# A change to a kernel

A Trainium2 kernel in Tile for eight cores. Each change is traced through the code before it is run; then its result is given, and at the end why.

## The inputs

From the reference program:

~~~python
kernel_name = 'mk_adaln_d1_jaxref_r8_dc4506'
_drawn_inputs = setup_float32
def setup_float32(seed: int=0):
    np.random.seed(seed)
    _w = jnp.asarray
    def _L0_attn_setup():
        import jax, jax.numpy as jnp
        import numpy as np
        HEADS = 16
        KV_HEADS = 4
        DIM_HEAD = 128
        DIM = 256
        ROPE_BASE = 10000.0
        def rotate_half(t):
            t1, t2 = jnp.split(t, 2, axis=-1)
            return jnp.concatenate((-t2, t1), axis=-1)
        def apply_rotary(t, cos, sin):
            return t * cos + rotate_half(t) * sin
        key = jax.random.key(0)
        ks = jax.random.split(key, 6)
        b, n = (4, 128)
        s = 1.0 / np.sqrt(DIM)
        x = jax.random.normal(ks[0], (b, n, DIM), dtype=jnp.float32)
        Wq = jax.random.normal(ks[1], (DIM, HEADS * DIM_HEAD), dtype=jnp.float32) * s
        Wk = jax.random.normal(ks[2], (DIM, KV_HEADS * DIM_HEAD), dtype=jnp.float32) * s
        Wv = jax.random.normal(ks[3], (DIM, KV_HEADS * DIM_HEAD), dtype=jnp.float32) * s
        Wo = jax.random.normal(ks[4], (HEADS * DIM_HEAD, DIM), dtype=jnp.float32) * s
        head_scale = 1.0 + 0.02 * jax.random.normal(ks[5], (1, HEADS, 1, 1), dtype=jnp.float32)
        return {'x': x, 'Wq': Wq, 'Wk': Wk, 'Wv': Wv, 'Wo': Wo, 'head_scale': head_scale}
    _L0_attn_in = _L0_attn_setup()
    def _L0_ffn_setup():
        import jax, jax.numpy as jnp
        import numpy as np
        TOP_K = 4
        key = jax.random.key(0)
        ks = jax.random.split(key, 5)
        H, I, E = (256, 96, 32)
        s = 0.02
        return {'hidden_states': jax.random.normal(ks[0], (1, 128, H), jnp.float32), 'router_w': jax.random.normal(ks[1], (E, H), jnp.float32) * s, 'gate_w': jax.random.normal(ks[2], (E, I, H), jnp.float32) * s, 'up_w': jax.random.normal(ks[3], (E, I, H), jnp.float32) * s, 'down_w': jax.random.normal(ks[4], (E, H, I), jnp.float32) * s}
    _L0_ffn_in = _L0_ffn_setup()
    _L0_c = _w((lambda *s: np.random.randn(*s).astype(np.float32) * 0.05)(4, 256))
    _L0_wmod = _w((lambda *s: np.random.randn(*s).astype(np.float32) * 0.05)(256, 6 * 256) * 256 ** (-0.5))
    _d = {'L0_attn_x': _L0_attn_in['x'], 'L0_attn_Wq': _L0_attn_in['Wq'], 'L0_attn_Wk': _L0_attn_in['Wk'], 'L0_attn_Wv': _L0_attn_in['Wv'], 'L0_attn_Wo': _L0_attn_in['Wo'], 'L0_attn_head_scale': _L0_attn_in['head_scale'], 'L0_ffn_router_w': _L0_ffn_in['router_w'], 'L0_ffn_gate_w': _L0_ffn_in['gate_w'], 'L0_ffn_up_w': _L0_ffn_in['up_w'], 'L0_ffn_down_w': _L0_ffn_in['down_w'], 'L0_c': _L0_c, 'L0_wmod': _L0_wmod}
    _x0 = _d['L0_attn_x']
    _d['L0_attn_x'] = jax.random.normal(jax.random.fold_in(jax.random.key(0), 1), (4, 1024, 256), dtype=_x0.dtype)
    del _x0
    return _d
def setup_float32(seed=0):
    import zlib
    import numpy as np
    out = dict(_drawn_inputs(seed))
    spreads = {}
    factors = {'L0_attn_head_scale': 8.0,
     'L0_ffn_router_w': 8.0,
     'L0_ffn_gate_w': 8.0,
     'L0_ffn_up_w': 8.0,
     'L0_ffn_down_w': 8.0}
    for name, (base, spread) in spreads.items():
        noise = np.random.default_rng([zlib.crc32(name.encode()), seed]).standard_normal(out[name].shape)
        drawn = base * np.exp(spread * noise) if base else spread * noise
        out[name] = jnp.asarray(drawn.astype(out[name].dtype))
    for name, factor in factors.items():
        out[name] = (out[name] * factor).astype(out[name].dtype)
    return out
def setup_inputs():
    return {k: jnp.asarray(v).astype(jnp.bfloat16) for k, v in setup_float32(0).items()}
~~~

## The kernel

This version passes the check below.

~~~python
import numpy as np
import ml_dtypes
import concourse.bass as bass
import concourse.tile as tile
from concourse import mybir
BF = mybir.dt.bfloat16
F32 = mybir.dt.float32
FH = mybir.dt.float16
ACTF = mybir.ActivationFunctionType
OP = mybir.AluOpType
GROUPS = [list(range(8))]
CORES = ("core_a", "core_b", "hbm")
def input_shard_spec():
    return {
        "L0_attn_x": (("core_a", "core_b"), None, None),
        "L0_c": (("core_a", "core_b"), None),
        "L0_ffn_gate_w": (CORES, None, None),
        "L0_ffn_up_w": (CORES, None, None),
        "L0_ffn_down_w": (CORES, None, None),
    }
def _consts():
    ident = np.eye(128, dtype=np.float32)
    k = np.arange(128)[:, None]
    q = np.arange(128)[None, :]
    tri = (k <= q).astype(np.float32)
    masks = np.stack([np.ones((128, 128), np.float32), tri, np.zeros((128, 128), np.float32)], axis=1)
    inv = 1.0 / 10000.0 ** (np.arange(0, 128, 2, dtype=np.float32) / 128.0)
    fr = np.arange(1024, dtype=np.float32)[None, :] * inv[:, None].astype(np.float32)
    cos = np.concatenate([np.cos(fr), np.cos(fr)], 0)
    sin = np.concatenate([np.sin(fr), -np.sin(fr)], 0)
    small = np.concatenate([ident, masks.reshape(128, 384)], 1)
    table = np.concatenate([ident, cos, sin], 1)
    return small.astype(ml_dtypes.bfloat16), table.astype(np.float16)
def kernel(tc, ins, outs):
    nc = tc.nc
    out = outs[0]
    x, c = ins["L0_attn_x"], ins["L0_c"]
    Wq, Wk, Wv, Wo = (ins["L0_attn_" + n] for n in ("Wq", "Wk", "Wv", "Wo"))
    hs, rw = ins["L0_attn_head_scale"], ins["L0_ffn_router_w"]
    gw, uw, dw, wmod = ins["L0_ffn_gate_w"], ins["L0_ffn_up_w"], ins["L0_ffn_down_w"], ins["L0_wmod"]
    V, S, P, T = nc.vector, nc.scalar, nc.gpsimd, nc.tensor
    small_np, table_np = _consts()
    small_d = nc.inline_tensor(small_np, name="small_consts")
    table_d = nc.inline_tensor(table_np, name="rope_table")
    half = V.partition_id() % 2
    from contextlib import ExitStack
    with ExitStack() as st:
        con = st.enter_context(tc.sbuf_pool(name="con", bufs=1))
        wk = st.enter_context(tc.sbuf_pool(name="wk", bufs=3))
        ps = st.enter_context(tc.psum_pool(name="ps", bufs=3))
        dr = st.enter_context(tc.tile_pool(name="dr", bufs=1, space=bass.MemoryType.DRAM))
        mhalf = con.tile([128, 8], F32, name="mhalf")
        P.memset(mhalf[:], -0.5)
        warm = con.tile([128, 1], F32, name="warm")
        P.memset(warm[:], 1.0)
        P.tensor_tensor(warm[:], warm[:], mhalf[:, 0:1], OP.pow)
        xs = con.tile([128, 8, 256], BF, name="xs")
        xv = x[0].rearrange("(t p) f -> p t f", p=128)
        nc.sync.dma_start(out=xs[:, 0:4], in_=xv[:, 0:4])
        cT = con.tile([128, 2], BF, name="cT")
        nc.scalar.dma_start(out=cT[:], in_=c[0].rearrange("(k p) -> p k", p=128), allow_slow_non_contiguous=True)
        nc.sync.dma_start(out=xs[:, 4:8], in_=xv[:, 4:8])
        setup = con.tile([128, 6144], BF, name="setup", tag="D")
        wm = setup[:, 0:3072].rearrange("p (k n) -> p k n", k=2)
        wmv = wmod[:, :].rearrange("(k p) n -> p k n", p=128)
        nc.scalar.dma_start(out=wm[:, :, 0:512], in_=wmv[:, :, 0:512])
        tab0 = con.tile([128, 2176], FH, name="tab0")
        ident = tab0[:, 0:128]
        tab = tab0[:, 128:2176].rearrange("p (a n) -> p a n", a=2)
        nc.sync.dma_start(out=tab0[:, 0:128], in_=table_d[:, 0:128])
        wks = con.tile([128, 2, 512], BF, name="wks")
        nc.sync.dma_start(out=wks[:], in_=Wk[:, :].rearrange("(k p) n -> p k n", p=128))
        wqs = con.tile([128, 2, 2048], BF, name="wqs", tag="A")
        wqv = Wq[:, :].rearrange("(k p) n -> p k n", p=128)
        nc.scalar.dma_start(out=wqs[:, :, 0:512], in_=wqv[:, :, 0:512])
        nc.sync.dma_start(out=tab0[:, 128:2176], in_=table_d[:, 128:2176])
        wvs = con.tile([128, 2, 512], BF, name="wvs")
        nc.scalar.dma_start(out=wvs[:], in_=Wv[:, :].rearrange("(k p) n -> p k n", p=128))
        sm = con.tile([128, 512], BF, name="sm")
        identb = sm[:, 0:128]
        nc.sync.dma_start(out=sm[:], in_=small_d[:, :])
        nc.sync.dma_start(out=wqs[:, :, 512:1024], in_=wqv[:, :, 512:1024])
        nc.sync.dma_start(out=wm[:, :, 512:1536], in_=wmv[:, :, 512:1536])
        gn = setup[:, 3072:3840].rearrange("p (t h) -> p t h", t=3)
        nc.sync.dma_start(out=gn, in_=gw[:, :, :].rearrange("e i h -> (e i) h").rearrange("(t p) h -> p t h", p=128))
        un = setup[:, 3840:4608].rearrange("p (t h) -> p t h", t=3)
        nc.sync.dma_start(out=un, in_=uw[:, :, :].rearrange("e i h -> (e i) h").rearrange("(t p) h -> p t h", p=128))
        dn = setup[:, 4608:5376].rearrange("p (k e i) -> p k e i", k=2, e=4)
        for k in range(2):
            nc.sync.dma_start(out=dn[:, k], in_=dw[:, k * 128:(k + 1) * 128, :].rearrange("e p i -> p e i"))
        nc.sync.dma_start(out=wqs[:, :, 1024:2048], in_=wqv[:, :, 1024:2048])
        wos = con.tile([128, 16, 256], BF, name="wos")
        nc.sync.dma_start(out=wos[:], in_=Wo[:, :].rearrange("(h p) n -> p h n", p=128))
        hsb = con.tile([128, 16], BF, name="hsb")
        nc.sync.dma_start(out=hsb[:], in_=hs[0].rearrange("h a b -> (a b) h").broadcast_to([128, 16]))
        rn = con.tile([32, 256], BF, name="rn")
        nc.sync.dma_start(out=rn[:], in_=rw[:, :])
        def ptile(shape, dt, tag):
            return ps.tile(shape, dt, tag=tag, name=tag, bufs={"s": 3, "po": 2, "m": 2, "y": 1}[tag])
        mv = con.tile([128, 8, 2], F32, name="mv")
        rstd = con.tile([128, 8], F32, name="rstd")
        ve = con.tile([128, 8], F32, name="ve")
        xn = con.tile([128, 8, 256], FH, name="xn", tag="E")
        def emit_ln(t0):
            for t in range(t0, t0 + 4):
                s6 = wk.tile([128, 6], F32, name="s6", bufs=4)
                V.bn_stats(s6[:], xs[:, t])
                V.bn_aggr(mv[:, t], s6[:])
            sl = slice(t0, t0 + 4)
            V.tensor_scalar(ve[:, sl], mv[:, sl, 1], 1e-5, None, OP.add)
            P.tensor_tensor(rstd[:, sl], ve[:, sl], mhalf[:, sl], OP.pow)
        def emit_xn(t0):
            for t in range(t0, t0 + 4):
                V.tensor_scalar(xn[:, t], xs[:, t], mv[:, t, 0:1], rstd[:, t:t + 1], OP.subtract, OP.mult)
        emit_ln(0)
        cf = con.tile([128, 2], F32, name="cf")
        S.activation(cf[:], cT[:], ACTF.Tanh, scale=0.5)
        sc0 = con.tile([128, 2], F32, name="sc0")
        V.scalar_tensor_tensor(sc0[:], cf[:], 1.0, cT[:], OP.add, OP.mult)
        scb = con.tile([128, 2], BF, name="scb")
        V.tensor_scalar(scb[:], sc0[:], 0.5, None, OP.mult)
        mods = con.tile([128, 4, 2], F32, name="mods")
        c1a = con.tile([128, 2, 2], F32, name="c1a")
        def emit_mod(a0):
            pm = ptile([128, 4], F32, "m")
            for a in range(2):
                off = (0, 256, 768, 1024)[a0 + a]
                for m in range(2):
                    for k in range(2):
                        T.matmul(pm[:, a * 2 + m:a * 2 + m + 1], wm[:, k, off + m * 128:off + (m + 1) * 128], scb[:, k:k + 1], start=(k == 0), stop=(k == 1))
            V.tensor_copy(mods[:, a0:a0 + 2].rearrange("p a b -> p (a b)"), pm[:])
            V.tensor_scalar(c1a[:, a0 // 2], mods[:, a0 + 1], 1.0, None, OP.add)
        gates = con.tile([128, 2, 256], F32, name="gates")
        def emit_gates():
            scB = con.tile([128, 2, 128], BF, name="scB")
            V.tensor_copy(scB[:], scb[:].unsqueeze(2).broadcast_to([128, 2, 128]))
            for a, off in enumerate((512, 1280)):
                pg = ptile([128, 256], F32, "m")
                for k in range(2):
                    T.matmul(pg[:], scB[:, k], wm[:, k, off:off + 256], start=(k == 0), stop=(k == 1))
                sg = wk.tile([128, 256], F32, name="sg", tag="f32t")
                V.tensor_scalar(sg[:], pg[:], 0.0, 2.0, OP.is_ge, OP.mult)
                mg = wk.tile([128, 256], F32, name="mg", tag="f32t")
                V.tensor_scalar(sg[:], sg[:], -1.0, None, OP.add)
                V.tensor_tensor(mg[:], pg[:], sg[:], OP.mult)
                V.scalar_tensor_tensor(gates[:, a], mg[:], 0.25, sg[:], OP.max, OP.mult)
        hT = con.tile([128, 2, 1024], FH, name="hT")
        def emit_hT(hf):
            for k in range(2):
                pt = ptile([128, 4, 128], FH, "m")
                for i in range(4):
                    T.transpose(pt[:, i], xn[:, hf * 4 + i, k * 128:(k + 1) * 128], ident)
                S.activation(hT[:, k, hf * 512:(hf + 1) * 512], pt[:].rearrange("p a b -> p (a b)"), ACTF.Identity, bias=mods[:, 0, k:k + 1], scale=c1a[:, 0, k:k + 1])
        emit_mod(0)
        emit_xn(0)
        emit_ln(4)
        emit_hT(0)
        emit_xn(4)
        emit_hT(1)
        hq = con.tile([128, 2, 512], FH, name="hq")
        for k in range(2):
            V.tensor_copy(hq[:, k].rearrange("p (j q) -> p j q", j=4), hT[:, k].rearrange("p (j h q) -> p j h q", j=4, h=2)[:, :, bass.ds(half, 1), :].rearrange("p j h q -> p j (h q)"))
        tabq = con.tile([128, 2, 512], FH, name="tabq")
        for k in range(2):
            V.tensor_copy(tabq[:, k].rearrange("p (j q) -> p j q", j=4), tab[:, k].rearrange("p (j h q) -> p j h q", j=4, h=2)[:, :, bass.ds(half, 1), :].rearrange("p j h q -> p j (h q)"))
        msk = con.tile([128, 2, 128], BF, name="msk")
        V.tensor_copy(msk[:], sm[:, 128:512].rearrange("p (a q) -> p a q", a=3)[:, bass.ds(1 - half, 2), :])
        xq = con.tile([128, 4, 256], BF, name="xq")
        V.tensor_copy(xq[:], xs[:].rearrange("p (j h) f -> p j h f", h=2)[:, :, bass.ds(half, 1), :].rearrange("p j h f -> p j (h f)"))
        V1 = con.tile([128, 8, 4, 129], BF, name="V1", tag="B")
        P.memset(V1[:, :, :, 128:129], 1.0)
        def emit_v(t):
            pv = ptile([128, 512], F32, "m")
            for k in range(2):
                T.matmul(pv[:], hT[:, k, t * 128:(t + 1) * 128], wvs[:, k], start=(k == 0), stop=(k == 1))
            S.copy(V1[:, t, :, 0:128], pv[:].rearrange("p (g d) -> p g d", g=4))
        def rope(dst, src_ps, cos, sin):
            qb = wk.tile([128, 512], FH, name="qb")
            S.copy(qb[:], src_ps[:])
            t1 = wk.tile([128, 512], FH, name="t1")
            t2 = wk.tile([128, 512], FH, name="t2")
            P.tensor_tensor(t1[:], qb[:], cos, OP.mult)
            V.tensor_tensor(t2[0:64], qb[64:128], sin[64:128], OP.mult)
            V.tensor_tensor(t2[64:128], qb[0:64], sin[0:64], OP.mult)
            V.tensor_tensor(dst, t1[:].rearrange("p (j q) -> p j q", j=4), t2[:].rearrange("p (j q) -> p j q", j=4), OP.add)
        kT = con.tile([128, 4, 1024], FH, name="kT")
        qT = con.tile([128, 4, 4, 4, 128], FH, name="qT", tag="C")
        def emit_k(g, hf):
            pk = ptile([128, 512], F32, "m")
            for k in range(2):
                T.matmul(pk[:], wks[:, k, g * 128:(g + 1) * 128], hT[:, k, hf * 512:(hf + 1) * 512], start=(k == 0), stop=(k == 1))
            rope(kT[:, g, hf * 512:(hf + 1) * 512].rearrange("p (j q) -> p j q", j=4), pk, tab[:, 0, hf * 512:(hf + 1) * 512], tab[:, 1, hf * 512:(hf + 1) * 512])
        def emit_q(g, r):
            h = g * 4 + r
            pq = ptile([128, 512], F32, "m")
            for k in range(2):
                T.matmul(pq[:], wqs[:, k, h * 128:(h + 1) * 128], hq[:, k], start=(k == 0), stop=(k == 1))
            rope(qT[:, g, :, r, :], pq, tabq[:, 0], tabq[:, 1])
        wloc = con.tile([128, 2304], BF, name="wloc", tag="F")
        WF = con.tile([128, 8, 2304], BF, name="WF")
        def emit_wprep():
            for a, src in enumerate((gn, un)):
                for k in range(2):
                    pt = ptile([128, 384], BF, "m")
                    for m in range(3):
                        T.transpose(pt[:, m * 128:(m + 1) * 128], src[:, m, k * 128:(k + 1) * 128], identb)
                    V.tensor_copy(wloc[:, a * 768 + k * 384:a * 768 + (k + 1) * 384], pt[:])
            for k in range(2):
                pt = ptile([128, 384], BF, "m")
                dv = dn[:, k].rearrange("p e i -> p (e i)")
                for m in range(3):
                    T.transpose(pt[:, m * 128:(m + 1) * 128], dv[:, m * 128:(m + 1) * 128], identb)
                V.tensor_copy(wloc[:, 1536:2304].rearrange("p (m n) -> p m n", m=3)[:, :, k * 128:(k + 1) * 128], pt[:].rearrange("p (m n) -> p m n", m=3))
            with tc.collective(replica_groups=GROUPS, shared_outs=[WF[:]], sems=1) as cc:
                (recv,) = cc.sems
                inc = cc.remote_dma_broadcast_einops(WF[:], wloc[:], remote_sem=recv, repeat="R p f -> S p R f")
                cc.wait_inc(recv, inc, acquire=[WF[:]])
        rT = con.tile([128, 2, 32], BF, name="rT")
        def emit_misc():
            pt = ptile([128, 2, 32], BF, "m")
            for k in range(2):
                T.transpose(pt[:, k], rn[:, k * 128:(k + 1) * 128], identb[0:32, 0:32])
            V.tensor_copy(rT[:], pt[:])
            P.tensor_tensor(wos[:], wos[:], hsb[:].unsqueeze(2).broadcast_to([128, 16, 256]), OP.mult)
        oTs = {}
        SCALE = float(1.0 / np.sqrt(128.0))
        rlb = con.tile([128, 64], F32, name="rlb")
        def emit_s(j, g):
            n = 2 * (j + 1)
            pT = wk.tile([128, 8, 512], BF, name="pT", bufs=2)
            for kt in [n - 2, n - 1] + list(range(n - 2)):
                s = ptile([128, 512], F32, "s")
                T.matmul(s[:], kT[:, g, kt * 128:(kt + 1) * 128], qT[:, g, j].rearrange("p r q -> p (r q)"), start=True, stop=True)
                S.activation(pT[:, kt], s[:], ACTF.Exp, scale=SCALE)
                if kt == n - 1:
                    pm_ = pT[:, n - 2:n].rearrange("p a (r q) -> p a r q", r=4)
                    (P if j >= 2 else V).tensor_tensor(pm_, pm_, msk[:].unsqueeze(2).broadcast_to([128, 2, 4, 128]), OP.mult)
            return pT
        def emit_pv(j, g, pT):
            n = 2 * (j + 1)
            if g == 0:
                oTs[j] = con.tile([128, 16, 128], FH, name="oT", bufs=2)
            on = wk.tile([128, 512], FH, name="on")
            for pr in range(2):
                po = ptile([128, 2, 129], F32, "po")
                for r in range(2):
                    rr = pr * 2 + r
                    for kt in range(n):
                        T.matmul(po[:, r], pT[:, kt, rr * 128:(rr + 1) * 128], V1[:, kt, g], start=(kt == 0), stop=(kt == n - 1))
                c0 = (j * 16) + g * 4 + pr * 2
                rl = rlb[:, c0:c0 + 2].unsqueeze(2)
                V.reciprocal(rl, po[:, :, 128:129])
                V.tensor_tensor(on[:, pr * 256:(pr + 1) * 256].rearrange("p (r d) -> p r d", r=2), po[:, :, 0:128], rl.broadcast_to([128, 2, 128]), OP.mult)
            pt = ptile([128, 4, 128], FH, "m")
            for r in range(4):
                T.transpose(pt[:, r], on[:, r * 128:(r + 1) * 128], ident)
            S.copy(oTs[j][:, g * 4:(g + 1) * 4, :], pt[:])
        x1 = con.tile([128, 4, 256], F32, name="x1")
        h2T = con.tile([128, 2, 4, 128], FH, name="h2T")
        wT = con.tile([32, 2, 256], BF, name="wT")
        def emit_post(j):
            pw = ptile([128, 256], F32, "m")
            for h in range(16):
                T.matmul(pw[:], oTs[j][:, h], wos[:, h], start=(h == 0), stop=(h == 15))
            ta = wk.tile([128, 256], F32, name="ta", tag="f32t")
            V.tensor_tensor(ta[:], pw[:], gates[:, 0], OP.mult)
            V.tensor_tensor(x1[:, j], ta[:], xq[:, j], OP.add)
            s6 = wk.tile([128, 6], F32, name="s6b")
            V.bn_stats(s6[:], x1[:, j])
            m2 = wk.tile([128, 2], F32, name="m2")
            V.bn_aggr(m2[:], s6[:])
            ve2 = wk.tile([128, 1], F32, name="ve2")
            V.tensor_scalar(ve2[:], m2[:, 1:2], 1e-5, None, OP.add)
            rs2 = wk.tile([128, 1], F32, name="rs2")
            P.tensor_tensor(rs2[:], ve2[:], mhalf[:, 0:1], OP.pow)
            xn2 = wk.tile([128, 256], FH, name="xn2")
            V.tensor_scalar(xn2[:], x1[:, j], m2[:, 0:1], rs2[:], OP.subtract, OP.mult)
            for k in range(2):
                pt = ptile([128, 128], FH, "m")
                T.transpose(pt[:], xn2[:, k * 128:(k + 1) * 128], ident)
                S.activation(h2T[:, k, j], pt[:], ACTF.Identity, bias=mods[:, 2, k:k + 1], scale=c1a[:, 1, k:k + 1])
            pr = ptile([128, 32], F32, "m")
            for k in range(2):
                T.matmul(pr[:], h2T[:, k, j], rT[:, k], start=(k == 0), stop=(k == 1))
            lg = wk.tile([128, 32], F32, name="lg")
            V.tensor_copy(lg[:], pr[:])
            t8 = wk.tile([128, 8], F32, name="t8")
            V.max(t8[:], lg[:])
            nm = wk.tile([128, 1], F32, name="nm")
            V.tensor_scalar(nm[:], t8[:, 0:1], -1.0, None, OP.mult)
            V.memset(t8[:, 4:8], -3.0e38)
            rep = wk.tile([128, 32], F32, name="rep")
            V.match_replace(rep[:], t8[:], lg[:], 3.0e38)
            ex = wk.tile([128, 32], F32, name="ex")
            S.activation(ex[:], lg[:], ACTF.Exp, bias=nm[:])
            V.tensor_tensor(rep[:], rep[:], lg[:], OP.not_equal)
            em = wk.tile([128, 32], F32, name="em")
            sm4 = wk.tile([128, 1], F32, name="sm4")
            V.scalar_tensor_tensor(em[:], ex[:], 0.5, rep[:], OP.mult, OP.mult, accum_out=sm4[:])
            rsm = wk.tile([128, 1], F32, name="rsm")
            V.reciprocal(rsm[:], sm4[:])
            wtok = wk.tile([128, 32], BF, name="wtok")
            V.tensor_scalar(wtok[:], em[:], rsm[:], 0.5, OP.mult, OP.mult)
            pt = ptile([32, 128], BF, "m")
            T.transpose(pt[:], wtok[:], identb)
            V.tensor_copy(wT[:, j // 2, (j % 2) * 128:(j % 2 + 1) * 128], pt[:])
        wBs = {}
        def emit_wb(pair, fresh=True):
            if fresh:
                wBs[pair] = con.tile([128, 24, 256], BF, name=f"wB{pair}", tag="DA"[pair])
            wB = wBs[pair]
            wd = dr.tile([32, 256], BF, name=f"wd{pair}")
            nc.sync.dma_start(out=wd[:], in_=wT[:, pair])
            wv = wB[:].rearrange("p (a m) n -> p a m n", m=3)
            sv = wd[:].rearrange("(a e) n -> e a n", e=4)
            pieces = [(0, 0, 96, 0), (0, 96, 32, 1), (1, 0, 64, 1), (1, 64, 64, 2), (2, 0, 32, 2), (2, 32, 96, 3)]
            for i, (m, p0, np_, e) in enumerate(pieces):
                src = sv[e:e + 1].broadcast_to([np_, 8, 256])
                nc.sync.dma_start(out=wv[p0:p0 + np_, :, m, :], in_=src)
        NPRE = 2
        hpre = [con.tile([128, 2, 256], BF, name=f"hpre{i}") for i in range(NPRE)]
        obs = [con.tile([128, 2, 256], BF, name=f"ob{p}") for p in range(2)]
        NI = 12
        def emit_gu(pair, i):
            G = ptile([128, 2, 256], F32, "s")
            U = ptile([128, 2, 256], F32, "po")
            for dst, base in ((G, 0), (U, 768)):
                for z in range(2):
                    r, m = divmod(2 * i + z, 3)
                    for k in range(2):
                        o = base + k * 384 + m * 128
                        T.matmul(dst[:, z], WF[:, r, o:o + 128], h2T[:, k, 2 * pair:2 * pair + 2].rearrange("p j q -> p (j q)"), start=(k == 0), stop=(k == 1))
            th = wk.tile([128, 2, 256], BF, name="th")
            S.activation(th[:], G[:], ACTF.Tanh, scale=0.5)
            av = wk.tile([128, 2, 256], BF, name="av")
            V.scalar_tensor_tensor(av[:], th[:], 1.0, G[:], OP.add, OP.mult)
            uv = wk.tile([128, 2, 256], BF, name="uv")
            V.tensor_tensor(uv[:], U[:], av[:], OP.mult)
            hv = hpre[i] if pair == 1 and i < NPRE else wk.tile([128, 2, 256], BF, name="hv")
            P.tensor_tensor(hv[:], uv[:], wBs[pair][:, 2 * i:2 * i + 2], OP.mult)
            return hv
        def emit_down(y, i, hv):
            for z in range(2):
                r, m = divmod(2 * i + z, 3)
                for tt in range(2):
                    T.matmul(y[:, tt], hv[:, z, tt * 128:(tt + 1) * 128], WF[:, r, 1536 + m * 256:1536 + (m + 1) * 256], start=(i == 0 and z == 0 and tt == 0), stop=(i == NI - 1 and z == 1), skip_group_check=True)
        def emit_ffn(pair, skip=0, lag=1, between=lambda i: None):
            y = ptile([128, 2, 256], F32, "y")
            hvs = list(hpre[:skip])
            for i in range(NI + lag):
                if skip <= i < NI:
                    hvs.append(emit_gu(pair, i))
                if i >= lag:
                    emit_down(y, i - lag, hvs[i - lag])
                between(i)
            ob = obs[pair]
            for tt in range(2):
                ty = wk.tile([128, 256], F32, name="ty", tag="f32t")
                V.tensor_tensor(ty[:], y[:, tt], gates[:, 1], OP.mult)
                V.tensor_tensor(ob[:, tt], ty[:], x1[:, 2 * pair + tt], OP.add)
        def emit_send(pair):
            ob = obs[pair]
            ev = con.tile([128, 8, 512], BF, name=f"ev{pair}", tag="BC"[pair])
            with tc.collective(replica_groups=GROUPS, shared_outs=[ev[:]], sems=1) as cc:
                (recv,) = cc.sems
                inc = cc.remote_dma_broadcast_einops(ev[:], ob[:].rearrange("p a b -> p (a b)"), remote_sem=recv, repeat="R p f -> S p R f")
                cc.wait_inc(recv, inc, acquire=[ev[:]])
            ov = out[:, :, :].rearrange("b (w j h p) f -> w b p h j f", w=2, j=2, h=2, p=128)
            evv = ev[:].rearrange("p (b h) (j f) -> b p h j f", h=2, j=2)
            for b in range(4):
                for h in range(2):
                    (nc.sync if h == 0 else nc.scalar).dma_start(out=ov[pair, b][:, h], in_=evv[b][:, h])
        def emit_check():
            ok = wk.tile([128, 64], F32, name="ok")
            cnt = wk.tile([128, 1], F32, name="cnt")
            V.tensor_scalar(ok[:], rlb[:], 1e20, None, OP.is_lt)
            V.scalar_tensor_tensor(ok[:], rlb[:], 1e-25, ok[:], OP.is_gt, OP.mult, accum_out=cnt[:])
            ones = wk.tile([128, 1], F32, name="ones")
            V.memset(ones[:], 1.0)
            pc = ptile([1, 1], F32, "m")
            T.matmul(pc[:], cnt[:], ones[:], start=True, stop=True)
            flag = con.tile([1, 1], mybir.dt.int32, name="flag")
            V.tensor_scalar(flag[:], pc[:], -1.0, 8192.0, OP.mult, OP.add)
            return nc.values_load(flag[0:1, 0:1], min_val=0, max_val=8192)
        def emit_exact():
            mq = wk.tile([128, 2, 128], F32, name="mq", bufs=1)
            for a in range(2):
                pt = ptile([128, 128], BF, "m")
                T.transpose(pt[:], msk[:, a], identb)
                V.tensor_scalar(mq[:, a], pt[:], -1.0, 1e30, OP.add, OP.mult)
            ss = con.tile([128, 1024], F32, name="ss", tag="E")
            pq = con.tile([128, 1024], BF, name="pq", tag="F")
            for j in range(4):
                n = 2 * (j + 1)
                for g in range(4):
                    pT = wk.tile([128, 8, 512], BF, name="pT", bufs=2)
                    for r in range(4):
                        for c0 in range(0, n, 4):
                            w = min(4, n - c0) * 128
                            s_ = ptile([128, 512], F32, "s")
                            T.matmul(s_[:, 0:w], qT[:, g, j, r], kT[:, g, c0 * 128:c0 * 128 + w], start=True, stop=True)
                            V.tensor_copy(ss[:, c0 * 128:c0 * 128 + w], s_[:, 0:w])
                        mt = ss[:, (n - 2) * 128:n * 128]
                        V.tensor_tensor(mt, mt, mq[:].rearrange("p a q -> p (a q)"), OP.add)
                        nm = wk.tile([128, 1], F32, name="nmx")
                        V.tensor_reduce(nm[:], ss[:, 0:n * 128], mybir.AxisListType.X, OP.max)
                        V.tensor_scalar(nm[:], nm[:], -SCALE, None, OP.mult)
                        S.activation(pq[:, 0:n * 128], ss[:, 0:n * 128], ACTF.Exp, bias=nm[:], scale=SCALE)
                        for c0 in range(0, n, 4):
                            w = min(4, n - c0)
                            pt = ptile([128, 4, 128], BF, "m")
                            for i in range(w):
                                T.transpose(pt[:, i], pq[:, (c0 + i) * 128:(c0 + i + 1) * 128], identb)
                            V.tensor_copy(pT[:, c0:c0 + w, r * 128:(r + 1) * 128], pt[:, 0:w])
                    emit_pv(j, g, pT)
                emit_post(j)
            emit_wb(0, fresh=False)
            emit_ffn(0)
            emit_wb(1, fresh=False)
            for i in range(NPRE):
                emit_gu(1, i)
        emit_k(0, 0)
        emit_q(0, 0)
        emit_k(0, 1)
        for r in range(1, 4):
            emit_q(0, r)
        for t in range(4):
            emit_v(t)
        pend = []
        def flush():
            for a in pend:
                emit_pv(*a)
                if a[1] == 3:
                    emit_post(a[0])
            pend.clear()
        def att(j, g):
            pT = emit_s(j, g)
            flush()
            pend.append((j, g, pT))
        extra = {0: emit_wprep, 1: emit_gates, 2: lambda: emit_mod(2), 3: emit_misc}
        for g in range(4):
            if g:
                emit_k(g, 0)
                for r in range(4):
                    emit_q(g, r)
                emit_k(g, 1)
            att(0, g)
            extra[g]()
            att(1, g)
            if g == 0:
                for t in range(4, 8):
                    emit_v(t)
        att(2, 0)
        emit_wb(0)
        for g in range(1, 4):
            att(2, g)
        for g in range(4):
            att(3, g)
        flush()
        bad = emit_check()
        emit_wb(1)
        emit_ffn(0)
        for i in range(NPRE):
            emit_gu(1, i)
        with tc.If(bad != 0, preferred_fallthrough_block=False):
            emit_exact()
        emit_send(0)
        emit_ffn(1, NPRE)
        emit_send(1)
~~~

## The check

Each version is built for the chip and then run in the instruction-level simulator with its race detector on. The run must end, and the outputs must be finite and agree with the reference within bounds. A version can fail by a data race, a semaphore race, a deadlock, NaN or inf, wrong values, a read of memory that it has not written, or a refusal by the build. The simulator fills memory that was never written with NaN and refuses most reads of bytes that still belong to an earlier tile. Tile gives a tile its slot at its first write; tiles of one tag take their slots in the order in which the code first writes them, while other ready work may be reordered; a deadlock over slots is found when the kernel is built. The race detector takes semaphore waits and drains, with what follows from them, as order. Queue order serves between TensorE's matmuls and transposes, except in the row-tile case below; on another engine it does not order a compute instruction's write after an earlier compute instruction's read, whatever the distance. It also counts as data races, when nothing orders them, two engines on one PSUM bank and 32-partition quadrant, reads included; two matmuls from different row tiles of one tiling mode into one bank and quadrant; and two Pool instructions in which different Q7 cores both read or both write the same 16 partitions, the cores being counted from each operand's start partition. A wait on an engine's compute instruction covers its earlier compute instructions. Most reads of SBUF or PSUM bytes last written under another tensor's name are refused, padding included.

## Change 1, to the kernel above

~~~diff
--- before.py
+++ after.py
@@ -54,47 +54,50 @@
         warm = con.tile([128, 1], F32, name="warm")
         P.memset(warm[:], 1.0)
         P.tensor_tensor(warm[:], warm[:], mhalf[:, 0:1], OP.pow)
+        dum = con.tile([128, 1], F32, name="dum")
+        S.activation(dum[:], mhalf[:, 0:1], ACTF.Tanh)
         xs = con.tile([128, 8, 256], BF, name="xs")
         xv = x[0].rearrange("(t p) f -> p t f", p=128)
-        nc.sync.dma_start(out=xs[:, 0:4], in_=xv[:, 0:4])
+        tab0 = con.tile([128, 2176], FH, name="tab0")
+        ident = tab0[:, 0:128]
+        tab = tab0[:, 128:2176].rearrange("p (a n) -> p a n", a=2)
         cT = con.tile([128, 2], BF, name="cT")
-        nc.scalar.dma_start(out=cT[:], in_=c[0].rearrange("(k p) -> p k", p=128), allow_slow_non_contiguous=True)
-        nc.sync.dma_start(out=xs[:, 4:8], in_=xv[:, 4:8])
         setup = con.tile([128, 6144], BF, name="setup", tag="D")
         wm = setup[:, 0:3072].rearrange("p (k n) -> p k n", k=2)
         wmv = wmod[:, :].rearrange("(k p) n -> p k n", p=128)
-        nc.scalar.dma_start(out=wm[:, :, 0:512], in_=wmv[:, :, 0:512])
-        tab0 = con.tile([128, 2176], FH, name="tab0")
-        ident = tab0[:, 0:128]
-        tab = tab0[:, 128:2176].rearrange("p (a n) -> p a n", a=2)
-        nc.sync.dma_start(out=tab0[:, 0:128], in_=table_d[:, 0:128])
         wks = con.tile([128, 2, 512], BF, name="wks")
-        nc.sync.dma_start(out=wks[:], in_=Wk[:, :].rearrange("(k p) n -> p k n", p=128))
         wqs = con.tile([128, 2, 2048], BF, name="wqs", tag="A")
         wqv = Wq[:, :].rearrange("(k p) n -> p k n", p=128)
-        nc.scalar.dma_start(out=wqs[:, :, 0:512], in_=wqv[:, :, 0:512])
-        nc.sync.dma_start(out=tab0[:, 128:2176], in_=table_d[:, 128:2176])
         wvs = con.tile([128, 2, 512], BF, name="wvs")
-        nc.scalar.dma_start(out=wvs[:], in_=Wv[:, :].rearrange("(k p) n -> p k n", p=128))
         sm = con.tile([128, 512], BF, name="sm")
         identb = sm[:, 0:128]
-        nc.sync.dma_start(out=sm[:], in_=small_d[:, :])
-        nc.sync.dma_start(out=wqs[:, :, 512:1024], in_=wqv[:, :, 512:1024])
-        nc.sync.dma_start(out=wm[:, :, 512:1536], in_=wmv[:, :, 512:1536])
+        ld = nc.sync.dma_start
+        ld(out=xs[:, 0:4], in_=xv[:, 0:4])
+        ld(out=cT[:], in_=c[0].rearrange("(k p) -> p k", p=128), allow_slow_non_contiguous=True)
+        ld(out=xs[:, 4:8], in_=xv[:, 4:8])
+        ld(out=wm[:, :, 0:512], in_=wmv[:, :, 0:512])
+        ld(out=tab0[:, 0:128], in_=table_d[:, 0:128])
+        ld(out=wks[:], in_=Wk[:, :].rearrange("(k p) n -> p k n", p=128))
+        ld(out=wqs[:, :, 0:512], in_=wqv[:, :, 0:512])
+        ld(out=tab0[:, 128:2176], in_=table_d[:, 128:2176])
+        ld(out=wvs[:], in_=Wv[:, :].rearrange("(k p) n -> p k n", p=128))
+        ld(out=sm[:], in_=small_d[:, :])
+        ld(out=wqs[:, :, 512:1024], in_=wqv[:, :, 512:1024])
+        ld(out=wqs[:, :, 1024:2048], in_=wqv[:, :, 1024:2048])
+        ld(out=wm[:, :, 512:1536], in_=wmv[:, :, 512:1536])
         gn = setup[:, 3072:3840].rearrange("p (t h) -> p t h", t=3)
-        nc.sync.dma_start(out=gn, in_=gw[:, :, :].rearrange("e i h -> (e i) h").rearrange("(t p) h -> p t h", p=128))
+        ld(out=gn, in_=gw[:, :, :].rearrange("e i h -> (e i) h").rearrange("(t p) h -> p t h", p=128))
         un = setup[:, 3840:4608].rearrange("p (t h) -> p t h", t=3)
-        nc.sync.dma_start(out=un, in_=uw[:, :, :].rearrange("e i h -> (e i) h").rearrange("(t p) h -> p t h", p=128))
+        ld(out=un, in_=uw[:, :, :].rearrange("e i h -> (e i) h").rearrange("(t p) h -> p t h", p=128))
         dn = setup[:, 4608:5376].rearrange("p (k e i) -> p k e i", k=2, e=4)
         for k in range(2):
-            nc.sync.dma_start(out=dn[:, k], in_=dw[:, k * 128:(k + 1) * 128, :].rearrange("e p i -> p e i"))
-        nc.sync.dma_start(out=wqs[:, :, 1024:2048], in_=wqv[:, :, 1024:2048])
+            ld(out=dn[:, k], in_=dw[:, k * 128:(k + 1) * 128, :].rearrange("e p i -> p e i"))
         wos = con.tile([128, 16, 256], BF, name="wos")
-        nc.sync.dma_start(out=wos[:], in_=Wo[:, :].rearrange("(h p) n -> p h n", p=128))
+        ld(out=wos[:], in_=Wo[:, :].rearrange("(h p) n -> p h n", p=128))
         hsb = con.tile([128, 16], BF, name="hsb")
-        nc.sync.dma_start(out=hsb[:], in_=hs[0].rearrange("h a b -> (a b) h").broadcast_to([128, 16]))
+        ld(out=hsb[:], in_=hs[0].rearrange("h a b -> (a b) h").broadcast_to([128, 16]))
         rn = con.tile([32, 256], BF, name="rn")
-        nc.sync.dma_start(out=rn[:], in_=rw[:, :])
+        ld(out=rn[:], in_=rw[:, :])
         def ptile(shape, dt, tag):
             return ps.tile(shape, dt, tag=tag, name=tag, bufs={"s": 3, "po": 2, "m": 2, "y": 1}[tag])
         mv = con.tile([128, 8, 2], F32, name="mv")
@@ -111,7 +114,8 @@
             P.tensor_tensor(rstd[:, sl], ve[:, sl], mhalf[:, sl], OP.pow)
         def emit_xn(t0):
             for t in range(t0, t0 + 4):
-                V.tensor_scalar(xn[:, t], xs[:, t], mv[:, t, 0:1], rstd[:, t:t + 1], OP.subtract, OP.mult)
+                last = V.tensor_scalar(xn[:, t], xs[:, t], mv[:, t, 0:1], rstd[:, t:t + 1], OP.subtract, OP.mult)
+            return last
         emit_ln(0)
         cf = con.tile([128, 2], F32, name="cf")
         S.activation(cf[:], cT[:], ACTF.Tanh, scale=0.5)
@@ -150,23 +154,27 @@
                 pt = ptile([128, 4, 128], FH, "m")
                 for i in range(4):
                     T.transpose(pt[:, i], xn[:, hf * 4 + i, k * 128:(k + 1) * 128], ident)
-                S.activation(hT[:, k, hf * 512:(hf + 1) * 512], pt[:].rearrange("p a b -> p (a b)"), ACTF.Identity, bias=mods[:, 0, k:k + 1], scale=c1a[:, 0, k:k + 1])
+                if k == 0:
+                    S.activation(hT[:, k, hf * 512:(hf + 1) * 512], pt[:].rearrange("p a b -> p (a b)"), ACTF.Identity, bias=mods[:, 0, k:k + 1], scale=c1a[:, 0, k:k + 1])
+                else:
+                    V.tensor_scalar(hT[:, k, hf * 512:(hf + 1) * 512], pt[:].rearrange("p a b -> p (a b)"), c1a[:, 0, k:k + 1], mods[:, 0, k:k + 1], OP.mult, OP.add)
         emit_mod(0)
+        emit_ln(4)
         emit_xn(0)
-        emit_ln(4)
         emit_hT(0)
-        emit_xn(4)
+        lastx = emit_xn(4)
         emit_hT(1)
         hq = con.tile([128, 2, 512], FH, name="hq")
         for k in range(2):
             V.tensor_copy(hq[:, k].rearrange("p (j q) -> p j q", j=4), hT[:, k].rearrange("p (j h q) -> p j h q", j=4, h=2)[:, :, bass.ds(half, 1), :].rearrange("p j h q -> p j (h q)"))
         tabq = con.tile([128, 2, 512], FH, name="tabq")
-        for k in range(2):
-            V.tensor_copy(tabq[:, k].rearrange("p (j q) -> p j q", j=4), tab[:, k].rearrange("p (j h q) -> p j h q", j=4, h=2)[:, :, bass.ds(half, 1), :].rearrange("p j h q -> p j (h q)"))
         msk = con.tile([128, 2, 128], BF, name="msk")
-        V.tensor_copy(msk[:], sm[:, 128:512].rearrange("p (a q) -> p a q", a=3)[:, bass.ds(1 - half, 2), :])
         xq = con.tile([128, 4, 256], BF, name="xq")
-        V.tensor_copy(xq[:], xs[:].rearrange("p (j h) f -> p j h f", h=2)[:, :, bass.ds(half, 1), :].rearrange("p j h f -> p j (h f)"))
+        with tc.issue_after(lastx.ins):
+            for k in range(2):
+                V.tensor_copy(tabq[:, k].rearrange("p (j q) -> p j q", j=4), tab[:, k].rearrange("p (j h q) -> p j h q", j=4, h=2)[:, :, bass.ds(half, 1), :].rearrange("p j h q -> p j (h q)"))
+            V.tensor_copy(msk[:], sm[:, 128:512].rearrange("p (a q) -> p a q", a=3)[:, bass.ds(1 - half, 2), :])
+            V.tensor_copy(xq[:], xs[:].rearrange("p (j h) f -> p j h f", h=2)[:, :, bass.ds(half, 1), :].rearrange("p j h f -> p j (h f)"))
         V1 = con.tile([128, 8, 4, 129], BF, name="V1", tag="B")
         P.memset(V1[:, :, :, 128:129], 1.0)
         def emit_v(t):
@@ -221,7 +229,9 @@
             for k in range(2):
                 T.transpose(pt[:, k], rn[:, k * 128:(k + 1) * 128], identb[0:32, 0:32])
             V.tensor_copy(rT[:], pt[:])
-            P.tensor_tensor(wos[:], wos[:], hsb[:].unsqueeze(2).broadcast_to([128, 16, 256]), OP.mult)
+            for q in range(4):
+                sl = slice(q * 4, q * 4 + 4)
+                V.tensor_tensor(wos[:, sl], wos[:, sl], hsb[:, sl].unsqueeze(2).broadcast_to([128, 4, 256]), OP.mult)
         oTs = {}
         SCALE = float(1.0 / np.sqrt(128.0))
         rlb = con.tile([128, 64], F32, name="rlb")
@@ -239,7 +249,7 @@
         def emit_pv(j, g, pT):
             n = 2 * (j + 1)
             if g == 0:
-                oTs[j] = con.tile([128, 16, 128], FH, name="oT", bufs=2)
+                oTs[j] = con.tile([128, 16, 128], FH, name="oT", bufs=3)
             on = wk.tile([128, 512], FH, name="on")
             for pr in range(2):
                 po = ptile([128, 2, 129], F32, "po")
@@ -257,7 +267,7 @@
             S.copy(oTs[j][:, g * 4:(g + 1) * 4, :], pt[:])
         x1 = con.tile([128, 4, 256], F32, name="x1")
         h2T = con.tile([128, 2, 4, 128], FH, name="h2T")
-        wT = con.tile([32, 2, 256], BF, name="wT")
+        wT = con.tile([32, 512], BF, name="wT")
         def emit_post(j):
             pw = ptile([128, 256], F32, "m")
             for h in range(16):
@@ -303,73 +313,94 @@
             V.tensor_scalar(wtok[:], em[:], rsm[:], 0.5, OP.mult, OP.mult)
             pt = ptile([32, 128], BF, "m")
             T.transpose(pt[:], wtok[:], identb)
-            V.tensor_copy(wT[:, j // 2, (j % 2) * 128:(j % 2 + 1) * 128], pt[:])
-        wBs = {}
-        def emit_wb(pair, fresh=True):
-            if fresh:
-                wBs[pair] = con.tile([128, 24, 256], BF, name=f"wB{pair}", tag="DA"[pair])
-            wB = wBs[pair]
-            wd = dr.tile([32, 256], BF, name=f"wd{pair}")
-            nc.sync.dma_start(out=wd[:], in_=wT[:, pair])
-            wv = wB[:].rearrange("p (a m) n -> p a m n", m=3)
+            V.tensor_copy(wT[:, j * 128:(j + 1) * 128], pt[:])
+        GRP = ((0, 1), (2,), (3,))
+        wB0 = None
+        wBs, evs, obs, NT, Z, NI = [], [], [], [], [], []
+        for sl in GRP:
+            NT.append(128 * len(sl))
+            Z.append(512 // NT[-1])
+            NI.append(24 // Z[-1])
+        def alloc_wb():
+            a = con.tile([128, 24, 256], BF, name="wBa", tag="D")
+            b = con.tile([128, 2, 24, 128], BF, name="wBb", tag="A")
+            wBs.extend([a[:], b[:, 0], b[:, 1]])
+        def emit_wb(u):
+            nt = NT[u]
+            t0 = GRP[u][0] * 128
+            wd = dr.tile([32, nt], BF, name=f"wd{u}")
+            nc.sync.dma_start(out=wd[:], in_=wT[:, t0:t0 + nt])
+            wv = wBs[u].rearrange("p (a m) n -> p a m n", m=3)
             sv = wd[:].rearrange("(a e) n -> e a n", e=4)
             pieces = [(0, 0, 96, 0), (0, 96, 32, 1), (1, 0, 64, 1), (1, 64, 64, 2), (2, 0, 32, 2), (2, 32, 96, 3)]
             for i, (m, p0, np_, e) in enumerate(pieces):
-                src = sv[e:e + 1].broadcast_to([np_, 8, 256])
+                src = sv[e:e + 1].broadcast_to([np_, 8, nt])
                 nc.sync.dma_start(out=wv[p0:p0 + np_, :, m, :], in_=src)
-        NPRE = 2
-        hpre = [con.tile([128, 2, 256], BF, name=f"hpre{i}") for i in range(NPRE)]
-        obs = [con.tile([128, 2, 256], BF, name=f"ob{p}") for p in range(2)]
-        NI = 12
-        def emit_gu(pair, i):
-            G = ptile([128, 2, 256], F32, "s")
-            U = ptile([128, 2, 256], F32, "po")
-            for dst, base in ((G, 0), (U, 768)):
-                for z in range(2):
-                    r, m = divmod(2 * i + z, 3)
+        for u in range(3):
+            obs.append(con.tile([128, NT[u] // 128, 256], BF, name=f"ob{u}"))
+        def emit_gu(u, i, GU=None):
+            z_, nt = Z[u], NT[u]
+            if GU is None:
+                GU = ptile([128, z_, nt], F32, "s"), ptile([128, z_, nt], F32, "po")
+            j0 = GRP[u][0]
+            for dst, base in zip(GU, (0, 768)):
+                for z in range(z_):
+                    r, m = divmod(z_ * i + z, 3)
                     for k in range(2):
                         o = base + k * 384 + m * 128
-                        T.matmul(dst[:, z], WF[:, r, o:o + 128], h2T[:, k, 2 * pair:2 * pair + 2].rearrange("p j q -> p (j q)"), start=(k == 0), stop=(k == 1))
-            th = wk.tile([128, 2, 256], BF, name="th")
+                        T.matmul(dst[:, z], WF[:, r, o:o + 128], h2T[:, k, j0:j0 + nt // 128].rearrange("p j q -> p (j q)"), start=(k == 0), stop=(k == 1))
+            return GU
+        def emit_act(u, i, GU):
+            z_, nt = Z[u], NT[u]
+            G, U = GU
+            th = wk.tile([128, z_, nt], BF, name="th")
             S.activation(th[:], G[:], ACTF.Tanh, scale=0.5)
-            av = wk.tile([128, 2, 256], BF, name="av")
+            av = wk.tile([128, z_, nt], BF, name="av")
             V.scalar_tensor_tensor(av[:], th[:], 1.0, G[:], OP.add, OP.mult)
-            uv = wk.tile([128, 2, 256], BF, name="uv")
+            uv = wk.tile([128, z_, nt], BF, name="uv")
             V.tensor_tensor(uv[:], U[:], av[:], OP.mult)
-            hv = hpre[i] if pair == 1 and i < NPRE else wk.tile([128, 2, 256], BF, name="hv")
-            P.tensor_tensor(hv[:], uv[:], wBs[pair][:, 2 * i:2 * i + 2], OP.mult)
+            hv = wk.tile([128, z_, nt], BF, name="hv")
+            P.tensor_tensor(hv[:], uv[:], wBs[u][:, z_ * i:z_ * (i + 1)], OP.mult)
             return hv
-        def emit_down(y, i, hv):
-            for z in range(2):
-                r, m = divmod(2 * i + z, 3)
-                for tt in range(2):
-                    T.matmul(y[:, tt], hv[:, z, tt * 128:(tt + 1) * 128], WF[:, r, 1536 + m * 256:1536 + (m + 1) * 256], start=(i == 0 and z == 0 and tt == 0), stop=(i == NI - 1 and z == 1), skip_group_check=True)
-        def emit_ffn(pair, skip=0, lag=1, between=lambda i: None):
-            y = ptile([128, 2, 256], F32, "y")
-            hvs = list(hpre[:skip])
-            for i in range(NI + lag):
-                if skip <= i < NI:
-                    hvs.append(emit_gu(pair, i))
-                if i >= lag:
-                    emit_down(y, i - lag, hvs[i - lag])
-                between(i)
-            ob = obs[pair]
-            for tt in range(2):
+        def emit_down(u, y, i, hv):
+            z_ = Z[u]
+            for z in range(z_):
+                r, m = divmod(z_ * i + z, 3)
+                for tt in range(NT[u] // 128):
+                    T.matmul(y[:, tt], hv[:, z, tt * 128:(tt + 1) * 128], WF[:, r, 1536 + m * 256:1536 + (m + 1) * 256], start=(i == 0 and z == 0 and tt == 0), stop=(i == NI[u] - 1 and z == z_ - 1), skip_group_check=True)
+        def emit_ffn(u, y, GU=None, end=lambda: None):
+            if GU is None:
+                GU = emit_gu(u, 0)
+            hv = emit_act(u, 0, GU)
+            for i in range(1, NI[u]):
+                h2 = emit_act(u, i, emit_gu(u, i))
+                emit_down(u, y, i - 1, hv)
+                hv = h2
+            end()
+            emit_down(u, y, NI[u] - 1, hv)
+        def new_y(u):
+            return ptile([128, NT[u] // 128, 256], F32, "m" if u else "y")
+        def emit_send(u, y):
+            ob = obs[u]
+            n = NT[u] // 128
+            for tt in range(n):
                 ty = wk.tile([128, 256], F32, name="ty", tag="f32t")
                 V.tensor_tensor(ty[:], y[:, tt], gates[:, 1], OP.mult)
-                V.tensor_tensor(ob[:, tt], ty[:], x1[:, 2 * pair + tt], OP.add)
-        def emit_send(pair):
-            ob = obs[pair]
-            ev = con.tile([128, 8, 512], BF, name=f"ev{pair}", tag="BC"[pair])
-            with tc.collective(replica_groups=GROUPS, shared_outs=[ev[:]], sems=1) as cc:
+                V.tensor_tensor(ob[:, tt], ty[:], x1[:, GRP[u][0] + tt], OP.add)
+            ev = evs[u]
+            with tc.collective(replica_groups=GROUPS, shared_outs=[ev], sems=1) as cc:
                 (recv,) = cc.sems
-                inc = cc.remote_dma_broadcast_einops(ev[:], ob[:].rearrange("p a b -> p (a b)"), remote_sem=recv, repeat="R p f -> S p R f")
-                cc.wait_inc(recv, inc, acquire=[ev[:]])
-            ov = out[:, :, :].rearrange("b (w j h p) f -> w b p h j f", w=2, j=2, h=2, p=128)
-            evv = ev[:].rearrange("p (b h) (j f) -> b p h j f", h=2, j=2)
-            for b in range(4):
-                for h in range(2):
-                    (nc.sync if h == 0 else nc.scalar).dma_start(out=ov[pair, b][:, h], in_=evv[b][:, h])
+                inc = cc.remote_dma_broadcast_einops(ev, ob[:].rearrange("p a b -> p (a b)"), remote_sem=recv, repeat="R p f -> S p R f")
+                cc.wait_inc(recv, inc, acquire=[ev])
+            ov = out[:, :, :].rearrange("b (j h p) f -> p h b j f", j=4, h=2, p=128)
+            evv = ev.rearrange("p (b h) (j f) -> p h b j f", h=2, j=n)
+            for h in range(2):
+                j0 = GRP[u][0]
+                if n == 1:
+                    (nc.sync, nc.scalar)[h].dma_start(out=ov[:, h, :, j0], in_=evv[:, h, :, 0])
+                else:
+                    for jj in range(n):
+                        (nc.sync, nc.scalar)[h].dma_start(out=ov[:, h, :, j0 + jj], in_=evv[:, h, :, jj])
         def emit_check():
             ok = wk.tile([128, 64], F32, name="ok")
             cnt = wk.tile([128, 1], F32, name="cnt")
@@ -414,18 +445,11 @@
                             V.tensor_copy(pT[:, c0:c0 + w, r * 128:(r + 1) * 128], pt[:, 0:w])
                     emit_pv(j, g, pT)
                 emit_post(j)
-            emit_wb(0, fresh=False)
-            emit_ffn(0)
-            emit_wb(1, fresh=False)
-            for i in range(NPRE):
-                emit_gu(1, i)
-        emit_k(0, 0)
-        emit_q(0, 0)
-        emit_k(0, 1)
-        for r in range(1, 4):
-            emit_q(0, r)
-        for t in range(4):
-            emit_v(t)
+            emit_wb(0)
+            emit_ffn(0, y0)
+            emit_wb(1)
+            emit_wb(2)
+            emit_gu(1, 0, GU1)
         pend = []
         def flush():
             for a in pend:
@@ -437,33 +461,54 @@
             pT = emit_s(j, g)
             flush()
             pend.append((j, g, pT))
+        emit_k(0, 0)
+        emit_q(0, 0)
+        for r in range(1, 4):
+            emit_q(0, r)
+        for t in range(2):
+            emit_v(t)
+        emit_k(0, 1)
+        for t in range(2, 6):
+            emit_v(t)
         extra = {0: emit_wprep, 1: emit_gates, 2: lambda: emit_mod(2), 3: emit_misc}
         for g in range(4):
-            if g:
-                emit_k(g, 0)
-                for r in range(4):
-                    emit_q(g, r)
-                emit_k(g, 1)
             att(0, g)
-            extra[g]()
+            if g < 3:
+                emit_k(g + 1, 0)
+                emit_q(g + 1, 0)
+                emit_q(g + 1, 1)
             att(1, g)
             if g == 0:
-                for t in range(4, 8):
-                    emit_v(t)
-        att(2, 0)
+                emit_v(6)
+                emit_v(7)
+            extra[g]()
+            if g < 3:
+                emit_q(g + 1, 2)
+                emit_q(g + 1, 3)
+            att(2, g)
+            if g < 3:
+                emit_k(g + 1, 1)
+        att(3, 0)
+        alloc_wb()
         emit_wb(0)
         for g in range(1, 4):
-            att(2, g)
-        for g in range(4):
             att(3, g)
         flush()
         bad = emit_check()
         emit_wb(1)
-        emit_ffn(0)
-        for i in range(NPRE):
-            emit_gu(1, i)
+        emit_wb(2)
+        y0 = new_y(0)
+        GU1 = []
+        emit_ffn(0, y0, end=lambda: GU1.extend(emit_gu(1, 0)))
         with tc.If(bad != 0, preferred_fallthrough_block=False):
             emit_exact()
-        emit_send(0)
-        emit_ffn(1, NPRE)
-        emit_send(1)
+        ev0 = con.tile([128, 8, 512], BF, name="ev0", tag="B")
+        ev1 = con.tile([128, 2, 8, 256], BF, name="ev1", tag="C")
+        evs.extend([ev0[:], ev1[:, 0], ev1[:, 1]])
+        y1, y2 = new_y(1), new_y(2)
+        emit_send(0, y0)
+        emit_ffn(1, y1, GU1)
+        GU2 = emit_gu(2, 0)
+        emit_send(1, y1)
+        emit_ffn(2, y2, GU2)
+        emit_send(2, y2)
~~~

### Trace

1. Hunks in diff order.
- Adds `dum` and a ScalarE Tanh. All loads go through `nc.sync.dma_start`, in a new order.
- `emit_xn` returns its last instruction. `emit_hT` puts k=1 on VectorE. `emit_ln(4)` moves ahead of `emit_xn(0)`. The `tabq`, `msk` and `xq` copies go under `issue_after`.
- `emit_misc` scales `wos` in four VectorE pieces.
- `oT` gets bufs=3. `wT` becomes `[32, 512]`.
- The FFN splits into three units, `GRP = ((0, 1), (2,), (3,))`. This alters tags D, A, B and C, `obs`, and PSUM tags "s", "po", "m" and "y".
- `emit_exact`'s tail uses `y0` and `GU1`.
- The main schedule is reordered: att(0,g), att(1,g), extras, att(2,g), then the att(3,*) pass.

2. Loads. Every moved `ld` writes the same tile slice as before: `xs` halves, `cT`, `wm`, three `wqs` pieces, `tab0` in two pieces. The `tile()` calls only move earlier. Each consumer still follows its write in program order, and Tile derives the semaphores from that. `dum` reads `mhalf[:, 0:1]`, which the memset wrote.

3. `emit_hT` k=1. `V.tensor_scalar` has one PSUM input (FH transposes) and two `[128,1]` F32 scalars, `c1a` and `mods`, with an SBUF output. OP.mult then OP.add equals Identity with scale and bias. `emit_mod(0)` wrote both scalars earlier. The operands are legal and the value is the same.

4. `issue_after(lastx.ins)`. The four copies in the block run on VectorE after the last `xn` op. Could `lastx` depend on any of them? It reads `xs`, `mv` and `rstd` only, so there is no cycle.

5. SBUF space, in bytes per partition with tiles rounded up to 32.
- `con`, the large tags: D 12288, A 12288, B 8256, C 16384, E 4096, F 4608, `WF` 36864, `oT` 3 x 4096 = 12288, `kT` 8192, `wos` 8192.
- With the remaining tiles, `con` comes to 160928.
- `wk`: `pT` 16384; `th`, `av`, `uv`, `hv` 12288; `qb`, `t1`, `t2` 9216; `on` 3072; `f32t` 3072; the rest brings it to 50272.
- The sum is 211200. The Trainium skill's page on SBUF gives 224 KiB less 16 KiB of scratch, about 208 KiB = 212992. That leaves about 1,700 bytes, so it appears to fit.

6. PSUM banks: "s" 3, "po" 2, "m" 2, "y" 1, total 8. Units 1 and 2 have `G` as `[128, 4, 128]` F32 = 2048 bytes, one bank. `GU1` holds one "s" and one "po" slot across the If, leaving 2 and 1 for `emit_exact`, whose `po` and `U` tiles can pass through one slot. `y1` and `y2` take both "m" slots, and no "m" tile comes later.

7. FFN indices. u=0: Z=2, NI=12. u=1 and 2: Z=4, NI=6. `divmod(z_ * i + z, 3)` covers 0 to 23; the last trip, i=5, z=3, gives 23, so r=7, m=2. `wBs[1][:, 20:24]` ends at 24. `hv[:, z, 0:128]` fits. In `emit_down`, `start` is set only on the first matmul, and the other columns of that bank find clear bits and overwrite. The indices hold.

8. Key and value order. att(0,0) needs `kT` block 0 and `V1` tiles 0 and 1. att(2,0)'s keys reach tile 5, and `emit_k(0, 1)` precedes it. `emit_v(6)` and `emit_v(7)` run before att(3,0). For g+1, `emit_k(g + 1, 0)` and all four `emit_q` precede att(0,g+1), and `emit_k(g + 1, 1)` precedes att(2,g+1).

9. `emit_post` order. `att` runs `emit_s`, then `flush()`, then appends, so each unit's post comes out in the following `att`, the last one's in the last `flush()`. The pend list by hand:
- g=0: att(0,0) pends (0,0); att(1,0) flushes (0,0); `extra[0]`; att(2,0) flushes (1,0).
- g=2: att(0,2) flushes (2,1); att(1,2) flushes (0,2); `extra[2]` is `emit_mod(2)`; att(2,2) flushes (1,2).
- g=3: att(0,3) flushes (2,2) and pends (0,3). Next is att(1,3). Its `flush()` meets (0,3), and `if a[1] == 3: emit_post(a[0])` calls `emit_post(0)`. Only after that does `extra[g]()` run `emit_misc`.

10. What does `emit_post(0)` read that `emit_misc` writes? `emit_misc` contains `V.tensor_copy(rT[:], pt[:])`, the only write of `rT` in the code, and the scaling of `wos` by `hsb`. `emit_post(0)` contains `T.matmul(pr[:], h2T[:, k, j], rT[:, k], ...)`. In program order this read comes before any write of `rT`.

11. Could scheduling repair that? Tile takes dependencies from the traced order, so the later copy is ordered after the read as a write after a read. It cannot become the producer. The old code had `att(0, g)`, `extra[g]()`, `att(1, g)`, so `emit_misc` came before the flush of (0,3). The new order drops that. `rT` is a `con` tile with a tag of its own and no earlier writer, so those bytes are unwritten, or the tile has no slot yet.

12. The same place reads `wos[:, h]` before the head scaling. Those bytes are loaded, so this would give wrong finite values for j=0. The `pw` matmul precedes the `pr` matmul, but it raises no error by itself.

13. Other posts. post(1) comes in att(2,3), after `emit_misc`. post(2) comes in att(3,0), and post(3) in the last `flush()`. `gates` (g=1) and `mods` 2 and 3 (g=2) precede post(0). `emit_wb(0)` reads `wT` columns 0 to 255 after posts 0 and 1. `oT` holds j=0, 1, 2 together in three slots, and j=3 waits for post(0).

14. Sends. `ev0` and `ev1` are first written after `emit_exact`, the last reader of `V1` and `qT`. Output indices j0+jj run 0 to 3, and `evv` with j=n splits 512 or 256 columns by 256. These agree.

15. Weighing. The read of `rT` before its only write is certain on every schedule and sits on the main path. The unscaled `wos` is also certain but shows only in the final comparison. The forecast is a failure on a read of unwritten memory, at the router matmul of `emit_post(0)`. The remaining doubt is whether the builder itself objects to the unwritten tile.

Verdict before the run: it reads memory that it has not written, or goes out of bounds (chance of passing: 3 in 100).

### Result

The version read memory that it had not written, or went out of bounds.

~~~text
concourse.bass_interp.WorkerFailure: Worker process crashed during simulation: 1 (exit code 1), 2 (exit code 1), 3 (exit code 1), 4 (exit code 1), 6 (exit code 1), 7 (exit code 1), 8 (exit code 1)
Worker 1 raised RuntimeError: Attempt to read data for sbuf tensor rT_246 (id: 48) accessed memory that's uninitialized
(The other workers' errors are in this exception's `raised`, and on stderr.)
~~~

## Trying a fix

Steps 9 to 11 found this fault. The message's `rT_246` is their `rT`, read by the router matmul of `emit_post(0)` inside `att(1, 3)`. The repair has to put `emit_misc` before that call, which also mends step 12's `wos` read.

~~~diff
--- before.py
+++ after.py
@@ -471,5 +471,5 @@
         for t in range(2, 6):
             emit_v(t)
-        extra = {0: emit_wprep, 1: emit_gates, 2: lambda: emit_mod(2), 3: emit_misc}
+        extra = {0: emit_wprep, 1: emit_gates, 2: lambda: emit_mod(2), 3: lambda: None}
         for g in range(4):
             att(0, g)
@@ -478,4 +478,6 @@
                 emit_q(g + 1, 0)
                 emit_q(g + 1, 1)
+            else:
+                emit_misc()
             att(1, g)
             if g == 0:
~~~

With the call between `att(0, 3)` and `att(1, 3)`, `rT` and the scaled `wos` precede `emit_post(0)`, as in the passing kernel. The `m` tile of `emit_misc` is released by its copy, and no tile is added. The first fault could hide one in the later FFN units or the two collectives into halves of `ev1`. Their indices and slot counts agree by hand. Chance of passing: 84 in 100.

The patched version passed the check.

The pass confirms that `rT` and the scaled `wos` now come before `emit_post(0)`, and the later FFN units and sends hid no fault that the check reports; the patched version was not run on a chip. The patch cures the fault. It gives up only the place of `emit_misc` after `att(1, 3)`; the other reordering stays. By the code, a call in the entry for g=2 in `extra` would also come before `emit_post(0)`.

## Why change 1 failed

The deciding rule is the traced order in the code: Tile takes dependencies from it, so a write traced after a read cannot feed that read. Before the change, `extra[g]()` stood between `att(0, g)` and `att(1, g)`, which put `emit_misc` ahead of the flush of (0,3).

A chip would be harmed too: by the code, the first router matmul would use whatever bytes lie in `rT`, and post(0) would use unscaled `wos`. Chip run: not run.

The trace in hindsight. The forecast of the failure was right, and steps 9 to 11 decided it. The result settles the doubt in step 15, "whether the builder itself objects to the unwritten tile": the build went through and the simulator refused the read. Step 12's second fault, unscaled `wos` for j=0, is real by the code and is absent from the patched version, because the same edit moves the scaling earlier. Step 5's "the rest brings it to 50272" and "With the remaining tiles" do not list every tile. The pass of the patched version, which adds no tile, shows that the layout builds.

To carry over. When a loop defers work through a pending list, and a change moves a one-time preparation call past one of the flushes, list for each flush what it traces and check that every tile it reads already has its write traced.
